# A change to a kernel

A Trainium2 kernel in raw Bass. Each change is traced through the code before it is run; then its result is given, and at the end why.

## The inputs

From the reference program:

~~~python
kernel_name = 'mk_xattn_ffn_d2_seqx_r8_d4d31c'
~~~

The reference program's inputs, by name, type and shape:

~~~text
x: float32 [16, 128, 128]
ctx_1024: float32 [16, 128, 128]
L0_xattn_Wq: float32 [128, 8]
L0_xattn_bq: float32 [8]
L0_xattn_Wout: float32 [128, 128]
L0_xattn_bout: float32 [128]
L0_ffn_fc1_A: float32 [32, 128, 64]
L0_ffn_fc1_B: float32 [32, 64, 512]
L0_ffn_fc2_A: float32 [32, 512, 64]
L0_ffn_fc2_B: float32 [32, 64, 128]
L0_ffn_fc1_logits: float32 [32]
L0_ffn_fc2_logits: float32 [32]
L1_xattn_Wq: float32 [128, 128]
L1_xattn_bq: float32 [128]
L1_xattn_Wk: float32 [128, 128]
L1_xattn_bk: float32 [128]
L1_xattn_Wv: float32 [128, 128]
L1_xattn_bv: float32 [128]
L1_xattn_Wo: float32 [128, 128]
L1_xattn_bo: float32 [128]
L1_ffn_w_r1: float32 [128, 32]
L1_ffn_b_r1: float32 [32]
L1_ffn_w_r2: float32 [32, 8]
L1_ffn_b_r2: float32 [8]
L1_ffn_w_h1: float32 [128, 32]
L1_ffn_b_h1: float32 [32]
L1_ffn_w_h2: float32 [32, 1]
L1_ffn_b_h2: float32 [1]
L1_ffn_expert_w1: float32 [8, 256, 64]
L1_ffn_expert_b1: float32 [8, 64]
L1_ffn_expert_w2: float32 [8, 64, 384]
L1_ffn_expert_b2: float32 [8, 384]
L1_ffn_w_s1: float32 [256, 64]
L1_ffn_b_s1: float32 [64]
L1_ffn_w_s2: float32 [64, 384]
L1_ffn_b_s2: float32 [384]
L1_ffn_shared_weight: float32 []
L1_ffn_w_f1: float32 [128, 256]
L1_ffn_b_f1: float32 [256]
L1_ffn_w_f2: float32 [256, 128]
L1_ffn_b_f2: float32 [128]
L1_ffn_integration_weight: float32 [128]
L1_ffn_mu: float32 [128]
~~~

## The kernel

This version passes the check below. Parts that the changes do not touch are left out, as marked.

~~~python
import numpy as np
import concourse.bass as bass
from concourse import mybir
from contextlib import ExitStack
B, S, D = 16, 128, 128
T = B * S
CH = 512
NCH = T // CH
BPC = CH // S
DH, HEADS = 8, 16
NF = S // 2 + 1
TOPK = int(2 * np.log(256))
PRIM, RANK, FF = 32, 64, 512
KC = PRIM * RANK // 128
FT = FF // 128
E, H, HT = 8, 64, 4
# ... lines 17 to 29 left out
PACK_B = [("ew1", 128, 2 * E * H), ("ws1", 128, 4 * H), ("wq", 128, D),
          ("wf1", 128, 2 * D), ("wh1", 128, 4 * 32), ("wh1f", 128, 32), ("bq", 128, 1),
          ("wr1", 128, 32), ("br1", 32, 1), ("wr2", 33, E), ("bh1", 128, 1),
          ("wh2", 128, 1), ("bh2", 128, 1), ("eb1", 128, HT), ("bs1", 128, 1), ("bf1", 128, 2),
          ("wf2", 128, 2 * D), ("bf2", 128, 1), ("iw", 128, 1), ("mu", 128, 1), ("sw", 128, 1),
          ("tile_expert", 128, HT), ("bias_expert", 128, 1), ("iota", 128, E), ("others", 128, 128),
          ("sel_e", 128, 3), ("bs2", 128, 3)]
PACK_C = [("ew2", 128, HT * 3 * D), ("ws2", 128, 3 * D), ("eb2", 128, 3 * D)]
# ... lines 38 to 43 left out
def build(nc, d_xtok, d_xT, d_ctxT, d_packA, d_packB, d_packC, d_a1, d_b1, d_a2, d_b2, d_out):
    F, BF, U32 = mybir.dt.float32, mybir.dt.bfloat16, mybir.dt.uint32
    FR = mybir.dt.float32r
# ... lines 47 to 52 left out
    with ctx:
        def sb(name, shape, dt=F):
            return ctx.enter_context(nc.sbuf_tensor(name, shape, dt))
        sems = {}
        def sem(name):
            if name not in sems:
                sems[name] = ctx.enter_context(nc.semaphore(name))
            return sems[name]
# ... lines 61 to 63 left out
        xT = sb("xT", [128, T])
        ctxT_at = (nc.sbuf_base + 31) // 32 * 32
        ctxT = sb("ctxT", [128, T])
# ... lines 67 to 70 left out
        a1_f = sb("a1", [128, KC * D])
        b2_at = (nc.sbuf_base + 31) // 32 * 32
        b2_f = sb("b2", [128, KC * D])
        a1 = a1_f[:, :].rearrange("p (k d) -> p k d", k=KC)
# ... lines 75 to 90 left out
        ps = ctx.enter_context(nc.psum_tensor("ps", [128, 8 * CH], F))
# ... lines 92 to 127 left out
        lrs = sb("lrs", [128, 2, BPC])
# ... lines 129 to 131 left out
        zT = zz[:, 2 * CH:4 * CH].rearrange("p (a n) -> p a n", a=2)
        hB = hB_f[:, :].rearrange("p (a f n) -> p a f n", a=2, f=FT)
        att = ring[:, 0:10 * CH].rearrange("p (w a n) -> p w a n", w=5, a=2)
        qT = att[:, 0]
        bqs = sb("bqs", [128, 1])
        bvo = sb("bvo", [128, 1])
        nmax = sb("nmax", [128, 2, BPC])
        nms = sb("nms", [128, 2, BPC])
        prob = att[:, 2].rearrange("p a (b k) -> p a b k", b=BPC)
        psum_ = sb("psum_", [128, 2, BPC])
        prec = sb("prec", [128, 2, BPC])
# ... lines 143 to 149 stand in the diff
        ident_h = nc.alloc_sbuf_tensor_at("ident_h", [128, 128], BF, offset=pA_at + 4 * (colA["sf"][1] // 8 * 8))
        rt = sb("rt", [128, 7, B])
        pq_2 = sb("pq", [128, 2, 2 * BPC])
        sq_2 = sb("sq", [128, 2, 2 * BPC])
        swc = sb("swc", [128, 8])
        cf2 = sb("cf2", [128, 2, B])
        minus_1 = sb("minus_1", [128, 2 * BPC])
        IDX0 = 14 * CH
        idx = ring[:, IDX0:IDX0 + T].bitcast(BF).rearrange("p (c a n) -> p c a n", c=NCH, a=2)
        m72 = xtok_f[:, 0:T // 2].bitcast(BF)
        cb = hB_f[:, :].rearrange("p (c a n) -> p c a n", c=NCH, a=2)
# ... lines 161 to 164 left out
        brem = ctxT[:, 2 * CH:2 * CH + 6 * D]
# ... lines 166 to 168 left out
        vT = a1_f
        hid_f = sb("hid", [128, HT * CH])
        hid = hid_f[:, :].rearrange("p (f n) -> p f n", f=HT)
        hs = wz[:, 2 * CH:3 * CH]
        hsh = sb("hsh", [128, 2, CH], FR)
        hm = (wz[:, 0:2 * CH].rearrange("p (k n) -> p k n", k=2),
              ring[:, IDX0 + T:IDX0 + T + 2 * CH].rearrange("p (k n) -> p k n", k=2))
        hm_even_at = (nc.sbuf_base + 31) // 32 * 32
        hm_even = sb("hm_even", [128, 2, NT, CH], FR)
        packC = nc.alloc_sbuf_tensor_at("packC", [128, nC], F, offset=hm_even_at)[:, :]
        def C(name):
            r, at, n = colC[name]
            return packC[0:r, at:at + n]
        last_w = nc.alloc_sbuf_tensor_at("last_w", [128, 6 * CH], F, offset=hm_even_at)[:, :]\
            .rearrange("p (a k n) -> p a k n", a=2, k=3)
        hm_odd = nc.alloc_sbuf_tensor_at("hm_odd", [128, 2, NT, CH], FR, offset=ring_at)
        ew2_hi = sb("ew2_hi", [128, HT * 3 * D], FR)
# ... lines 186 to 191 stand in the diff
        w1x_hi = placed("w1x_hi", W1C, b2_at)
        w1x_lo = placed("w1x_lo", W1C, pB_at + 4 * colB["ew1"][1])
        x_hi, x_lo = (placed(n, CH, xtok_at + 4 * (2 + i) * CH) for i, n in enumerate(("x_hi", "x_lo")))
        wf1_hi = placed("wf1_hi", 2 * D, b2_at + 4 * (W1C + CH))
        wf1_lo = placed("wf1_lo", 2 * D, pA_at + 4 * (nA - 2 * D))
        wh1_hi = sb("wh1_hi", [128, 128], FR)[:, :]
        wh1_lo = placed("wh1_lo", 128, pB_at + 4 * colB["wh1"][1])
        wh2s = sb("wh2s", [128, 1], FR)
        xn_hi, xn_lo = placed("xn_hi", CH, ctxT_at + 4 * 3 * CH), placed("xn_lo", CH, zz_at + 4 * 2 * CH)
        h1s = placed("h1s", CH, kv_at + 4 * 7 * CH)
        v_hi, v_lo = placed("v_hi", CH, b2_at + 4 * W1C), placed("v_lo", CH, pA_at)
# ... lines 203 to 205 left out
        al = ctxT[:, 0:3 * CH].rearrange("p (k n) -> p k n", k=3)
# ... lines 207 to 209 left out
        rr = ctxT[:, 3 * CH:4 * CH]
        res = xT
        def ck(c):
            return slice(c * CH, (c + 1) * CH)
        ident = A("ident")
        block = ctx.enter_context(nc.Block())
        def hid_bank(s, j):
            if s <= 1:
                return bank[((2, 3), (7, 6))[s][order(s).index(j) % 2]]
            return bank[(6, 7)[j % 2]]
        def order(s):
# ... lines 221 to 228 stand in the diff
            return bank[2 + g % 2][:, 0:VB * VK].rearrange("p (b n) -> p b n", b=VB)
        STEPS = ITER * NCH
        ALPHA, BETA, GATE = 0, 1, 2
        def parts(s):
            return (BETA, GATE) if s < NCH else (BETA, ALPHA, GATE)
        def group(s, i):
            return 2 * s + i if s < NCH else 2 * NCH + 3 * (s - NCH) + i
        def group_of(s, part):
            return group(s, parts(s).index(part))
        def owner(n):
            s = next(r for r in range(STEPS) if n < group(r, len(parts(r))))
            return s, parts(s)[n - group(s, 0)]
        LAST = group(STEPS - 1, 2)
        def group_ps(n):
            at = (n + 1) % 2 * 3 * CH
            return ps[:, at:at + 3 * CH].rearrange("p (k n) -> p k n", k=3)
        HC = CH // 2
        def cut(i):
            return slice(i * HC, (i + 1) * HC)
        def refined(engine, n):
# ... lines 249 to 254 stand in the diff
            for which, c in (("att", t - 1), ("ffn", t + 2), ("rt", t - 2)):
                if 0 <= c < NCH:
                    LN[which, c] = len(LN)
        @block.sync
        def _(sp):
            for dst, src, name in ((pA[:, :], d_packA, "in_A"),
                                   (ctxT[:, 0:T // 2], d_ctxT[:, 0:T // 2], "in_ctx_0"),
                                   (ctxT[:, T // 2:T], d_ctxT[:, T // 2:T], "in_ctx_1"),
                                   (xtok[:, :, :], d_xtok, "in_xtok"), (xT[:, :], d_xT, "in_x"),
                                   (a1[:, :, :], d_a1, "in_a1")):
                sp.dma_start(dst, src).then_inc(sem(name), 16)
            for i in range(4):
                sp.dma_start(b1_piece(i), d_b1[:, i * KP:(i + 1) * KP, :]).then_inc(sem(f"in_b1_{i}"), 16)
            sp.dma_start(b2[:, :, :], d_b2).then_inc(sem("in_b2"), 16)
            for f in range(FT):
                if f:
                    sp.wait_ge(sem("w1_piece"), f)
# ... lines 272 to 277 stand in the diff
            for i in range(2):
                part = slice((NCH - 1) * CH + i * HC, (NCH - 1) * CH + (i + 1) * HC)
                sp.wait_ge(sem("res"), NCH + i)
                sp.dma_start(d_out[:, part], res[:, part]).then_inc(sem("out"), 16)
            sp.wait_ge(sem("out"), 16 * (NCH + 1))
        @block.gpsimd
        def _(pool):
            pool.memset(mhalf[:, :], -0.5).then_inc(sem("mhalf"), 1)
            pool.memset(ones[:, :], 1.0).then_inc(sem("ones"), 1)
            pool.memset(minus_1[:, :], -1.0).then_inc(sem("minus_1"), 1)
            pool.wait_ge(sem("mhalf"), 1)
            pool.wait_ge(sem("veps"), 1)
            pool.tensor_tensor(rstd[:, :], veps[:, :], mhalf[:, :], ALU.pow).then_inc(sem("rstd"), 1)
# ... lines 291 to 299 stand in the diff
            pooled = [0]
            def link(ins):
                pooled[0] += 1
                ins.then_inc(sem("pool_chain"), 1)
                pool.wait_ge(sem("pool_chain"), pooled[0])
            def weigh(c):
                t = slice(c * BPC, (c + 2) * BPC)
                pq, sq = pq_2[:, :, :], sq_2[:, :, :]
                pool.wait_ge(sem("de"), c // 2 + 1)
                pool.wait_ge(sem("first"), c // 2 + 1)
                link(pool.tensor_scalar(pq[:, 1, :], rt[:, 6, t], 1.0, None, ALU.add))
                link(pool.tensor_tensor(pq[:, 0, :], pq[:, 1, :], minus_1[:, :], ALU.pow))
                link(pool.tensor_tensor(pq[:, 1, :], rt[:, 6, t], pq[:, 0, :], ALU.mult))
                link(pool.tensor_scalar(pq, pq, swc[:, 4:5], None, ALU.mult))
                link(pool.tensor_tensor(sq, pq, rt[:, 5, t].unsqueeze(1).to_broadcast([128, 2, 2 * BPC]), ALU.mult))
                link(pool.tensor_tensor(pq, pq, sq, ALU.subtract))
                for k in range(2):
                    pool.tensor_tensor(cf2[:, k, t], sq[:, k, :], pq[:, 1 - k, :], ALU.add)\
                        .then_inc(sem("cf2"), 1)
                pool.wait_ge(sem("cf2"), c + 2)
# ... lines 320 to 329 stand in the diff
            for i, n in enumerate(("log1", "log2")):
                act.activation(lg_e[:, i, :], A(n), ACT.Exp, bias=lg_n[:, i:i + 1],
                               accum_out=lg_n[:, 2 + i:3 + i]).then_inc(sem("lge"), 1)
            act.wait_ge(sem("cw_ps"), 1)
            act.activation(cw[:, :, :], bank[1][0:NF, 0:2 * D].rearrange("p (a d) -> p a d", a=2),
                           ACT.Copy).then_inc(sem("cw"), 1)
            act.wait_ge(sem("wvo_ps"), 1)
            act.activation(A("wv"), bank[6][:, 0:D], ACT.Copy).then_inc(sem("wvo"), 1)
            for g in range(VG):
                b0, nb = g * VB, min(VB, B - g * VB)
                act.wait_ge(sem("v_ps"), g + 1)
                act.wait_ge(sem("k8"), g + 1)
                act.activation(vtok[:, b0:b0 + nb, :], vk_bank(g)[:, 0:nb, 0:D], ACT.Copy)\
                    .then_inc(sem("v"), 1)
            for c in range(NCH):
                act.wait_ge(sem("k_ps"), c + 1)
                act.activation(kT[:, ck(c)], bank[6 + c % 2][:, :], ACT.Identity, bias=A("bk"))\
# ... lines 347 to 349 left out
            act.wait_ge(sem("w1_ps"), 1)
            act.activation(w1[:, :], bank[6][:, :], ACT.Copy).then_inc(sem("w1"), 1)
            act.wait_ge(sem("y_ps"), 1)
            act.activation(yb[:, :], bank[4][:, 0:128], ACT.Identity, bias=A("bout")).then_inc(sem("yb"), 1)
            def ln_evac(which, c, dst):
                act.wait_ge(sem("zt_ps"), LN[which, c] + 1)
                act.activation(dst, bank[6][:, :], ACT.Copy).then_inc(sem("z"), 1)
# ... lines 357 to 371 left out
            def q_evac(c):
# ... lines 373 to 377 left out
                act.activation(qT[:, c % 2, :], bank[5][:, :], ACT.Identity, bias=bqs[:, 0:1], scale=SCALE)\
# ... lines 379 to 387 left out
            def r1_gelu(c):
# ... lines 389 to 391 left out
                act.activation(r1[0:32, c % 2, :], router_bank(c)[0:32, :], ACT.Gelu, bias=W("br1"))\
                    .then_inc(sem("r1"), 1)
            def second_exp(c):
                act.wait_ge(sem("dl"), c // 2 + 1)
                t = slice(c * BPC, (c + 2) * BPC)
                act.activation(rt[:, 6, t], rt[:, 4, t], ACT.Exp).then_inc(sem("de"), 1)
            def expand_evac(c, ba, bb):
                for k in range(2):
                    act.wait_ge(sem("idx_ps"), 2 * c + k + 1)
                    act.activation(idx[:, c, k, :], bank[(ba, bb)[k]][:, :], ACT.Copy)\
                        .then_inc(sem("idx"), 1)
            def weights_evac(c, ba, bb):
                for k in range(2):
                    act.wait_ge(sem("c_ps"), 2 * c + k + 1)
                    act.activation(cb[:, c, k, :], bank[(ba, bb)[k]][:, :], ACT.Copy).then_inc(sem("cb"), 1)
            def hidden_gelus(s, tiles=range(HT + 1)):
                for j in tiles:
                    act.wait_ge(sem("hid_ps"), 5 * s + order(s).index(j) + 1)
                    if j == HT:
                        if s >= 1:
                            act.wait_ge(sem("hsl"), s)
                        act.activation(hs, hid_bank(s, HT), ACT.Gelu, bias=W("bs1")).then_inc(sem("hs"), 1)
                        if s >= 2:
                            act.wait_ge(sem("part_ps"), group(s - 1, 0))
                        act.activation(hsh[:, s % 2, :], hid_bank(s, HT), ACT.Gelu, bias=W("bs1"))\
                            .then_inc(sem("hsu"), 1)
                    else:
                        if s >= 1:
                            act.wait_ge(sem("hm") if j else sem("hlo"), (HT - 1) * (s - 1) + j if j else hlo_at(s - 1, 0))
                        if s == 0 and j == order(0)[0]:
                            act.wait_ge(sem("bp"), 1)
                            act.wait_ge(sem("ew2_lo"), 2)
                        if j == 0:
                            if s >= 2:
                                act.wait_ge(sem("part_ps"), group(s - 1, 0))
                            act.activation(masked(s)[:, 0, 0, :], hid_bank(s, 0), ACT.Gelu,
# ... lines 428 to 433 left out
            act.activation(ew2_hi[:, :], C("ew2"), ACT.Copy).then_inc(sem("ew2_hi"), 1)
            act.activation(ws2_hi[:, :], C("ws2"), ACT.Copy).then_inc(sem("ew2_hi"), 1)
            act.wait_ge(sem("w2_ps"), 1)
            act.activation(w2[:, :, :], bank[7][:, :].rearrange("p (a d) -> p a d", a=FT), ACT.Copy)\
# ... lines 438 to 440 left out
            for t in range(NCH):
# ... lines 442 to 453 left out
                    z_ffn(t + 2)
                if a:
                    exps(t - 1)
                if t == 1:
                    act.wait_ge(sem("in_B"), 16)
                    act.activation(swc[:, 0:1], W("sw"), ACT.Exp, scale=-1.0).then_inc(sem("swe"), 1)
                    act.activation(w1x_hi, pB[:, colB["ew1"][1]:colB["ew1"][1] + W1C], ACT.Copy)\
                        .then_inc(sem("w1x_hi"), 1)
                    act.activation(wf1_hi, W("wf1"), ACT.Copy).then_inc(sem("wf1_hi"), 1)
                    act.activation(wh1_hi, W("wh1"), ACT.Copy).then_inc(sem("wf1_hi"), 1)
                    act.activation(wh2s[:, :], W("wh2"), ACT.Copy).then_inc(sem("wf1_hi"), 1)
# ... lines 465 to 470 stand in the diff
            second_exp(0)
            expand_evac(0, 2, 3)
            hidden_gelus(0, (1, 2))
            ln_evac("rt", 2, xi[:, ck(2)])
            hidden_gelus(0, (0, 3))
            r1_gelu(2)
            hidden_gelus(0, (HT,))
            expand_evac(1, 3, 5)
            hidden_gelus(1, (1,))
            ln_evac("rt", 3, xi[:, ck(3)])
            hidden_gelus(1, (0,))
            r1_gelu(3)
            hidden_gelus(1, (2, 3, HT))
            def state_high(s):
                c = s % NCH
                act.wait_ge(sem("hid_ps"), 5 * s)
                if s >= NCH:
                    act.wait_ge(sem("xi"), c + 1)
                act.activation(x_hi, xi[:, ck(c)], ACT.Copy).then_inc(sem("xhi"), 1)
                if s >= NCH:
                    act.wait_ge(sem("v1"), c + 1)
                    act.activation(v_hi, vT[:, ck(c)], ACT.Copy).then_inc(sem("vhi"), 1)
# ... lines 493 to 506 left out
            def refine2(s):
# ... lines 508 to 510 left out
                act.activation(rr, bank[7], ACT.Identity, bias=bfi[:, 0:1], scale=iwh[:, 0:1])\
                    .then_inc(sem("rr"), 1)
                act.wait_ge(sem("h2_ps"), s + 1)
                act.activation(th, bank[6], ACT.Tanh, bias=bh2h[:, 0:1], scale=0.5)\
                    .then_inc(sem("th"), 1)
            def squashed(s, part):
# ... lines 517 to 519 left out
                if part == BETA:
                    if s >= NCH:
                        act.wait_ge(sem("xi"), s % NCH + 1)
                    else:
                        act.wait_ge(sem("z"), LN["rt", s] + 1)
                    act.activation(ne, xi[:, ck(s % NCH)], ACT.Identity, bias=W("mu"), scale=-1.0)\
                        .then_inc(sem("ne"), 1)
                act.wait_ge(sem("part_ps"), n + 1)
                out = (al, bg[:, 0], bg[:, 1])[part]
                f, scale, bias = (ACT.Softplus, 1.0, W("bs2", BETA, BETA + 1)) if part == BETA else \
                    (ACT.Tanh, 0.5, bs2h[:, part:part + 1])
                act.activation(out[:, 0], group_ps(n)[:, 0], f, scale=scale, bias=bias).then_inc(sem("squash"), 1)
                act.activation(out[:, 1:3], group_ps(n)[:, 1:3], f, scale=scale).then_inc(sem("squash"), 1)
            def last_gate():
                n = group_of(STEPS - 1, GATE)
                for k in range(2):
                    act.wait_ge(sem("stream_ps"), k + 1)
                    act.activation(bg[:, 1, k], group_ps(n)[:, k, :], ACT.Tanh, scale=0.5,
                                   bias=0.0 if k else bs2h[:, GATE:GATE + 1]).then_inc(sem("stream"), 1)
                act.wait_ge(sem("stream_ps"), 3)
                for i in range(2):
                    act.activation(bg[:, 1, 2, cut(i)], group_ps(n)[:, 2, cut(i)], ACT.Tanh, scale=0.5)\
# ... lines 542 to 552 left out
            def last_halt(i):
# ... lines 554 to 556 left out
                act.activation(th[:, cut(i)], bank[4 + i][:, 0:HC], ACT.Tanh, bias=bh2h[:, 0:1], scale=0.5)\
# ... lines 558 to 593 left out
        def _(dve):
# ... lines 595 to 600 left out
            for i, n in enumerate(("log1", "log2")):
# ... lines 602 to 622 left out
            for i in range(2):
                for half in range(2):
                    p = slice(64 * half, 64 * half + 64)
# ... lines 626 to 628 left out
            dve.wait_ge(sem("in_a1"), 16)
            dve.tensor_tensor(a1[:, :, :], a1[:, :, :], wcol[:, 0, :].unsqueeze(2).to_broadcast([128, KC, D]),
                              ALU.mult).then_inc(sem("a1s"), 1)
# ... lines 632 to 637 left out
            link(dve.tensor_tensor(qt[:, 1], qps, qt[:, 0], ALU.subtract))
# ... lines 639 to 646 left out
            for n, (i, j) in enumerate(((0, 0), (1, 1), (0, 1), (1, 0))):
                last = dve.tensor_tensor_reduce(out=junk[:, n, :], in0=fr[:, i, 0, :], in1=fr[:, j, 1, :],
                                                scale=1.0, scalar=0.0, op0=ALU.mult, op1=ALU.add,
# ... lines 650 to 652 left out
            dve.tensor_scalar(red[:, 4:5], red[:, 0:1], red[:, 1:2], A("a1"), ALU.add, ALU.mult)\
                .then_inc(sem("spec"), 1)
            dve.tensor_scalar(red[:, 5:6], red[:, 3:4], red[:, 2:3], A("a1"), ALU.subtract, ALU.mult)\
# ... lines 656 to 672 left out
            link(dve.tensor_tensor_reduce(out=ecor[:, 1, :], in0=ecor[:, 0, :], in1=junk[:, 4, :],
                                          scale=1.0, scalar=0.0, op0=ALU.mult, op1=ALU.add,
                                          accum_out=red[:, 7:8]))
            dve.reciprocal(red[:, 8:9], red[:, 7:8]).then_inc(sem("wspec"), 1)
            for n, name in enumerate(("cf", "sf")):
                dve.tensor_tensor_reduce(out=junk[:, n, :], in0=ecor[:, 1, :], in1=A(name),
                                         scale=1.0, scalar=0.0, op0=ALU.mult, op1=ALU.add,
# ... lines 680 to 689 left out
            dve.scalar_tensor_tensor(ab_f[:, 3, :], vs, wc, ab_f[:, 1, :], ALU.mult, ALU.subtract)\
# ... lines 691 to 696 left out
            for c in range(NCH):
                xv = xT[:, ck(c)].rearrange("p (b h c) -> p b h c", b=BPC, h=HEADS)
# ... lines 699 to 713 left out
            def ln_scale(which, c):
                n = LN[which, c]
                t = bank[n % 2]
                dve.wait_ge(sem("lrs"), n + 1)
                if n >= 2:
                    dve.wait_ge(sem("zt_ps"), n - 1)
                for j in range(BPC):
                    dve.tensor_scalar(ztok[:, n % 2, j, :], t[:, j * D:(j + 1) * D], lmv[:, n % 2, j, 0:1],
                                      lrs[:, n % 2, j:j + 1], ALU.subtract, ALU.mult)\
                        .then_inc(sem("ztok"), 1)
            def ffn_add(c):
                dve.wait_ge(sem("fo_ps"), c + 1)
                dve.tensor_tensor(xT[:, ck(c)], bank[4][:, :], xT[:, ck(c)], ALU.add)\
# ... lines 727 to 745 left out
            def att_add(c):
                dve.wait_ge(sem("o_ps"), c + 1)
                dve.scalar_tensor_tensor(xT[:, ck(c)], bank[7][:, :], bvo[:, 0:1], xT[:, ck(c)],
                                         ALU.add, ALU.add).then_inc(sem("x3"), 1)
            def logits(c):
                t = slice(c * BPC, (c + 1) * BPC)
# ... lines 752 to 754 left out
            def route(c):
                t = slice(c * BPC, (c + 2) * BPC)
# ... lines 757 to 768 left out
                dve.tensor_tensor(rt[:, 4, t], rt[:, 2, t], rt[:, 0, t], ALU.subtract).then_inc(sem("dl"), 1)
# ... lines 770 to 774 left out
                dve.tensor_tensor(rt[:, 5, t], rt[:, 1, t], rt[:, 3, t], ALU.is_lt).then_inc(sem("first"), 1)
            def slot_masks(c):
                dve.wait_ge(sem("idx"), 2 * c + 2)
                for k in range(2):
                    p = slice(64 * k, 64 * k + 64)
                    dve.tensor_scalar(m72[p, ck(c)], idx[p, c, k, :], W("bias_expert")[p], None, ALU.is_equal)\
                        .then_inc(sem("m72"), 1)
            def kept(s, j):
                c = s % NCH
                dve.wait_ge(sem("hid"), hid_at(s, j))
                if j == 1:
                    dve.wait_ge(sem("idx"), 2 * (c + 1))
# ... lines 787 to 811 stand in the diff
                c = s % NCH
                if s >= 1:
                    dve.wait_ge(sem("hid_ps"), 5 * s)
                if s < 2:
                    dve.tensor_copy(x_hi, xi[:, ck(c)]).then_inc(sem("xhi"), 1)
                dve.wait_ge(sem("xhi"), s + 1)
                dve.tensor_tensor(x_lo, xi[:, ck(c)], x_hi.bitcast(F), ALU.subtract).then_inc(sem("xlo"), 1)
                if s >= NCH:
# ... lines 820 to 838 stand in the diff
                dve.tensor_tensor(hsh[64:128, s % 2, :], hs[64:128, :], hsh[64:128, s % 2, :].bitcast(F),
                                  ALU.subtract).then_inc(sem("hsl"), 1)
            ln_stats("ffn", 0)
            ln_scale("ffn", 0)
            def consts():
                dve.wait_ge(sem("in_B"), 16)
                dve.tensor_scalar(bqs[:, :], W("bq"), SCALE, None, ALU.mult).then_inc(sem("bqs"), 1)
                dve.tensor_scalar(iwh[:, :], W("iw"), 0.5, None, ALU.mult).then_inc(sem("consts"), 1)
                dve.tensor_scalar(bfi[:, :], W("bf2"), W("iw"), 0.5, ALU.mult, ALU.mult).then_inc(sem("consts"), 1)
                dve.tensor_scalar(bh2h[:, :], W("bh2"), 0.5, None, ALU.mult).then_inc(sem("consts"), 1)
                dve.tensor_copy(others[:, :], W("others")).then_inc(sem("others"), 1)
                dve.tensor_copy(ident_h[:, :], ident).then_inc(sem("others"), 1)
# ... lines 851 to 857 left out
            def bias_parts():
# ... lines 859 to 861 left out
                link(dve.tensor_tensor(brem[:, 0:3 * D], bias, piece[:, 0, 0:3 * D], ALU.subtract))
                link(dve.tensor_copy(piece[:, 1, 0:3 * D], brem[:, 0:3 * D]))
                link(dve.tensor_tensor(brem[:, 3 * D:6 * D], brem[:, 0:3 * D], piece[:, 1, 0:3 * D],
                                       ALU.subtract))
# ... lines 866 to 869 left out
                dve.scalar_tensor_tensor(bp_e[:, :], piece[:, 2, 0:3 * D], W(sel, 2, 3), bp_e[:, :],
                                         ALU.mult, ALU.add).then_inc(sem("bp"), 1)
            def weights_low():
                dve.wait_ge(sem("ew2_hi"), 2)
                dve.tensor_tensor(ew2_lo[:, :], C("ew2"), ew2_hi[:, :].bitcast(F), ALU.subtract)\
                    .then_inc(sem("ew2_lo"), 1)
                dve.tensor_tensor(ws2_lo[:, :], C("ws2"), ws2_hi[:, :].bitcast(F), ALU.subtract)\
                    .then_inc(sem("ew2_lo"), 1)
# ... lines 878 to 882 left out
            for t in range(NCH):
# ... lines 884 to 899 left out
                if t == 2:
                    shared_share()
                    dve.wait_ge(sem("w1x_hi"), 1)
                    dve.tensor_tensor(w1x_lo, pB[:, colB["ew1"][1]:colB["ew1"][1] + W1C],
                                      w1x_hi.bitcast(F), ALU.subtract).then_inc(sem("w1x_lo"), 1)
                    dve.wait_ge(sem("wf1_hi"), 3)
                    dve.tensor_tensor(wf1_lo, W("wf1"), wf1_hi.bitcast(F), ALU.subtract).then_inc(sem("wf1_lo"), 1)
                    dve.tensor_tensor(wh1_lo, W("wh1"), wh1_hi.bitcast(F), ALU.subtract).then_inc(sem("wf1_lo"), 1)
                    dve.tensor_tensor(wh2s[64:96, :], W("wh2")[64:96, :], wh2s[64:96, :].bitcast(F),
                                      ALU.subtract).then_inc(sem("wf1_lo"), 1)
                if a:
                    att_pt(t - 1)
                if t == 3:
                    dve.wait_ge(sem("z"), LN["rt", 0] + 1)
                    state_split(0)
# ... lines 915 to 923 left out
            slot_masks(0)
            kept(0, 1)
            att_norm(3)
            lower(0, 1)
            kept(0, 2)
            att_pt(3)
            lower(0, 2)
# ... lines 931 to 933 left out
            state_split(1)
            ln_scale("rt", 3)
            slot_masks(1)
            lower(0, 0)
            kept(0, 3)
            lower(0, 3)
            shared_halves(0)
            kept(1, 1)
# ... lines 942 to 944 left out
            def last_factors():
                s, c = STEPS - 1, NCH - 1
                v = vT[:, ck(c)]
                def twice(a):
                    return a.unsqueeze(1).to_broadcast([128, 2, CH])
                dve.wait_ge(sem("part_ps"), group(s - 1, 2) + 1)
# ... lines 951 to 955 left out
            def stepped(s):
                c, it2 = s % NCH, s >= NCH
                x, v = xi[:, ck(c)], vT[:, ck(c)]
# ... lines 959 to 994 left out
            def last_stepped():
                s = STEPS - 1
                x, g = xi[:, ck(s % NCH)], bg[:, 1]
                for k in range(2):
                    dve.wait_ge(sem("stream"), k + 1)
                    link(dve.scalar_tensor_tensor(g[:, k], g[:, k], 1.0, al[:, k], ALU.add, ALU.mult))
                    link(dve.scalar_tensor_tensor(g[:, 0], g[:, k], 0.05, g[:, 0] if k else x, ALU.mult, ALU.add))
                dve.wait_ge(sem("h1_ps"), s)
                for i in range(2):
                    dve.wait_ge(sem("stream"), 3 + i)
                    link(dve.scalar_tensor_tensor(g[:, 2, cut(i)], g[:, 2, cut(i)], 1.0, al[:, 2, cut(i)],
                                                  ALU.add, ALU.mult))
                    dve.scalar_tensor_tensor(xn[:, cut(i)], g[:, 2, cut(i)], 0.05, g[:, 0, cut(i)],
                                             ALU.mult, ALU.add).then_inc(sem("xn"), 1)
            def last_refine():
                c = (NCH - 1) * CH
# ... lines 1011 to 1017 stand in the diff
                    link(dve.scalar_tensor_tensor(rr[:, cut(i)], bank[3 * (1 - i)][:, 0:HC], W("bf2"), th[:, cut(i)],
                                                  ALU.add, ALU.mult))
                    dve.tensor_tensor(res[:, out], xT[:, out], rr[:, cut(i)], ALU.add).then_inc(sem("res"), 1)
            def refine(s):
                c = s % NCH
                dve.wait_ge(sem("rr"), s + 1)
                dve.wait_ge(sem("th"), s + 1)
                link(dve.scalar_tensor_tensor(rr, th, 1.0, rr, ALU.add, ALU.mult))
# ... lines 1026 to 1032 stand in the diff
                if s >= 1:
                    refined(dve, s)
                dve.tensor_copy(xn_hi, xn).then_inc(sem("xnhi"), 1)
                dve.wait_ge(sem("xnhi"), s + 1)
                dve.tensor_tensor(xn_lo, xn, xn_hi.bitcast(F), ALU.subtract).then_inc(sem("xnlo"), 1)
            def halt_low(s):
                dve.wait_ge(sem("h1"), s + 1)
                dve.tensor_tensor(h1s[32:64, :], h1[32:64, :], h1s[32:64, :].bitcast(F), ALU.subtract)\
                    .then_inc(sem("h1lo"), 1)
            for s in range(STEPS):
                if s >= 1:
                    stepped(s - 1)
# ... lines 1045 to 1059 left out
        def _(pe):
            def mm(out, lhsT, rhs, start=True, stop=True):
                return pe.matmul(out, lhsT, rhs, start=start, stop=stop)
# ... lines 1063 to 1071 left out
            for g in range(VG):
# ... lines 1073 to 1077 left out
                for j in range(min(VB, B - g * VB)):
                    b = g * VB + j
                    last = mm(vk_bank(g)[:, j, :], ctxT[:, b * S:(b + 1) * S],
                              pA[:, colA["wv"][1]:colA["wv"][1] + VK])
                last.then_inc(sem("v_ps"), 1)
            for c in range(NCH):
# ... lines 1084 to 1087 left out
                mm(bank[6 + c % 2][:, :], A("wk"), ctxT[:, ck(c)]).then_inc(sem("k_ps"), 1)
            pe.wait_ge(sem("in_x"), 16)
            for b in range(B):
                last = mm(bank[0][:, b * DH:(b + 1) * DH], xT[:, b * S:(b + 1) * S], A("wq8"))
            last.then_inc(sem("q8_ps"), 1)
            def compose_w1(i):
# ... lines 1094 to 1097 left out
                last.then_inc(sem("w1_ps" if i == KC // KP - 1 else "w1_piece"), 1)
            pe.wait_ge(sem("a1s"), 1)
# ... lines 1100 to 1122 left out
            def ln_tok(which, c, ready):
# ... lines 1124 to 1127 left out
                for j in range(BPC):
                    t = c * BPC + j
                    last = pe.transpose(bank[n % 2][:, j * 128:(j + 1) * 128], xT[:, t * 128:(t + 1) * 128],
# ... lines 1131 to 1133 left out
            def busy(n, out):
                for _ in range(n):
                    pe.wait_ge(sem("ew2_hi"), 1)
                    mm(out, ew2_hi[:, 0:D], ew2_hi[:, 0:CH])
            def ln_zt(which, c):
# ... lines 1139 to 1143 left out
                busy(FILL.get((which, c), 0), bank[6])
# ... lines 1145 to 1192 left out
            def router1(c):
# ... lines 1194 to 1197 left out
                mm(router_bank(c)[0:32, :], W("wr1"), xi[:, ck(c)]).then_inc(sem("r1_ps"), 1)
            def router2(c):
                pe.wait_ge(sem("r1"), c + 1)
                for j in range(BPC):
                    last = mm(router_bank(c)[:, j * E:(j + 1) * E], r1[:, c % 2, j * 128:(j + 1) * 128], W("wr2"))
# ... lines 1203 to 1220 left out
            def hidden(s, tiles=range(HT + 1)):
# ... lines 1222 to 1226 left out
                for j in tiles:
                    o, wd = (j * 128, E * H) if j < HT else (2 * E * H, 2 * H)
                    at = order(s).index(j)
                    if at >= 2:
                        pe.wait_ge(sem("hid"), HT * s + at - 1)
# ... lines 1232 to 1242 left out
                    out, w = hid_bank(s, j), slice(o, o + 128)
                    if j == 0:
                        pe.wait_ge(sem("others"), 1)
                        pe.wait_ge(sem("m72"), 2 * (c + 1))
                        mm(out, others[:, :], m72[:, ck(c)], stop=False)
# ... lines 1248 to 1250 left out
                    if it2:
                        w = slice(o + wd, o + wd + 128)
# ... lines 1253 to 1270 left out
            for t in range(NCH):
# ... lines 1272 to 1274 left out
                if t == 2:
                    pe.wait_ge(sem("r1one"), 1)
# ... lines 1277 to 1322 left out
            hidden(0, (HT,))
            router2(2)
            ln_tok("rt", 3, "x3")
            pe.wait_ge(sem("hid"), HT)
            expand(1, 3, 5)
            pe.wait_ge(sem("bp"), 1)
            pe.wait_ge(sem("ew2_lo"), 2)
            def controls(s, part, before=None, between={}):
                c = s % NCH
                n = group_of(s, part)
                o = slice(part * D, (part + 1) * D)
                sh, lo, hi = (bank[3 * ((n + 1) % 2) + k] for k in range(3))
                top, bot = slice(0, 64), slice(64, 128)
                m = masked(s)
                h = hsh[:, s % 2, :]
                rows_last = part == BETA
                def weights(w, j):
                    return w[:, j * 3 * D + part * D:j * 3 * D + (part + 1) * D]
# ... lines 1341 to 1345 left out
                def row_tiles(first):
                    pe.wait_ge(sem("m72"), 2 * (c + 1))
                    pe.wait_ge(sem("hsl"), s + 1)
                    pe.wait_ge(sem("hlo"), hlo_at(s, 0))
                    w_hi, w_lo = weights(ew2_hi, 0), weights(ew2_lo, 0)
                    mm(lo, bp_e[top, o], m72[top, ck(c)], start=first, stop=False)
                    mm(hi, bp_e[bot, o], m72[bot, ck(c)], start=first, stop=False)
                    mm(lo, w_hi[top, :], m[top, 0, 0, :], start=False, stop=False)
                    mm(hi, w_hi[bot, :], m[bot, 0, 0, :], start=False, stop=False)
                    mm(lo, w_lo[top, :], m[top, 0, 0, :], start=False, stop=False)
                    mm(hi, w_lo[bot, :], m[bot, 0, 0, :], start=False, stop=False)
                    mm(lo, w_hi[top, :], m[top, 1, 0, :], start=False, stop=not first)
                    mm(hi, w_hi[bot, :], m[bot, 1, 0, :], start=False, stop=not first)
# ... lines 1359 to 1361 left out
                    pe.wait_ge(sem("lg"), 3)
                elif n == 1:
                    pe.wait_ge(sem("hsu"), 1)
                    pe.wait_ge(sem("lg"), 4)
                else:
                    pe.wait_ge(sem("squash"), 2 * (n - 1))
                if not rows_last:
                    row_tiles(True)
                    if before:
                        before()
                    shared(False)
                for i in (1, 3, 5, 2, 4, 6) if n == LAST else range(1, NT):
# ... lines 1374 to 1383 stand in the diff
                        last.then_inc(sem("stream_ps"), 1)
                if rows_last:
                    shared(True)
                    last = row_tiles(False)
                if n != LAST:
                    last.then_inc(sem("part_ps"), 1)
            def refine_a(s):
                pe.wait_ge(sem("wf1_lo"), 3)
                pe.wait_ge(sem("xnlo"), s + 1)
                for j in range(2):
                    w = slice(j * 128, (j + 1) * 128)
                    if s >= 1:
# ... lines 1396 to 1408 left out
            def refine_b(s):
                pe.wait_ge(sem("fhg"), 2 * s + 2)
                pe.wait_ge(sem("h1lo"), s + 1)
                if s + 3 < STEPS:
                    pe.wait_ge(sem("hid"), HT * (s + 4))
# ... lines 1414 to 1420 left out
            for s in range(STEPS):
# ... lines 1422 to 1425 left out
                if s == 0:
                    def next_hidden():
# ... lines 1428 to 1433 left out
                        hidden(1, (3, HT))
                    def weights_0():
                        pe.wait_ge(sem("hid"), 2 * HT)
# ... lines 1437 to 1444 left out
                def expand_3():
                    pe.wait_ge(sem("hid"), 3 * HT)
# ... lines 1447 to 1462 left out
                controls(s, BETA, between={1: {2: expand_3, 5: weights_1}, 2: {3: weights_2, 6: weights_3}}.get(s, {}))
# ... lines 1464 to 1468 left out
            for k in range(4):
                mm(bank[3], ew2_hi[:, 0:D], masked(STEPS - 1)[:, 0, 1, :])
            for i in range(2):
                pe.wait_ge(sem("xn"), STEPS + i)
                for k, w in enumerate((W("wh1f"), W("wf1", 0, 128), W("wf1", 128, 256))):
# ... lines 1474 to 1485 left out
def kernel(**inputs):
# ... lines 1487 to 1499 left out
    shape_only = {"cl": np.cos(ang).T, "sl": np.sin(ang).T, "cf": np.cos(ang), "sf": np.sin(ang),
# ... lines 1501 to 1504 left out
              "tile_expert": np.repeat(np.array(ORDER).reshape(HT, 2).T - E, H, axis=0),
# ... lines 1506 to 1519 left out
    parts.update(
# ... lines 1521 to 1531 left out
        ew2=x("expert_w2")[order].reshape(HT, 128, 3 * D).transpose(1, 0, 2).reshape(128, -1),
# ... lines 1533 to 1544 left out
    arrays = {
        "xtok": np.ascontiguousarray(g["x"].transpose(1, 0, 2)),
        "xT": np.ascontiguousarray(g["x"].transpose(2, 0, 1).reshape(D, T)),
        "ctxT": np.ascontiguousarray(g["ctx_1024"].transpose(2, 0, 1).reshape(D, T)),
# ... lines 1549 to 1563 left out
~~~

## The check

Each version is built for the chip and then run in the instruction-level simulator with its race detector on. The run must end, and the outputs must be finite and agree with the reference within bounds. A version can fail by a data race, a semaphore race, a deadlock, NaN or inf, wrong values, a read of memory that it has not written, or a refusal by the build. The simulator fills memory that was never written with NaN and refuses most reads of bytes that still belong to an earlier tile.

## Change 1, to the kernel above

~~~diff
--- before.py
+++ after.py
@@ -143,7 +143,7 @@
         pn = att[:, 3].rearrange("p a (b k) -> p a b k", b=BPC)
         pT = att[:, 4].rearrange("p a (b k) -> p a b k", b=BPC)
         xi = sb("xi", [128, T])
-        r1 = ctxT[0:33, 0:2 * CH].rearrange("p (a n) -> p a n", a=2)
+        r1 = a1_f[0:33, 0:2 * CH].rearrange("p (a n) -> p a n", a=2)
         lg = sb("lg", [128, B, E])
         eq_2 = sb("eq", [128, 2 * BPC, E])
         tif = sb("tif", [128, B, 2], BF)
@@ -186,6 +186,8 @@
         ew2_lo = sb("ew2_lo", [128, HT * 3 * D], FR)
         ws2_hi = sb("ws2_hi", [128, 3 * D], FR)
         ws2_lo = sb("ws2_lo", [128, 3 * D], FR)
+        ew2_neg, ew2_low_neg = (nc.alloc_sbuf_tensor_at(n, [128, 2 * 3 * D], FR, offset=ctxT_at + 4 * i * 6 * D)
+                                for i, n in enumerate(("ew2_neg", "ew2_low_neg")))
         W1C = 2 * E * H + 4 * H
         def placed(name, cols, at):
             return nc.alloc_sbuf_tensor_at(name, [128, cols], FR, offset=at)[:, :]
@@ -221,8 +223,20 @@
             return {0: (1, 2, 0, 3, HT), 1: (1, 0, 2, 3, HT)}.get(s, tuple(range(HT + 1)))
         def hid_at(s, j):
             return HT * s + order(s).index(j) + 1
+        MOVED = (1, 2, 3)
+        def lowered(s):
+            return {0: (1, 2, 0, 3), 1: (1, 0)}.get(s, (0, 1) if s in MOVED else (0, 1, 2, 3))
         def hlo_at(s, j):
-            return HT * s + ((3, 1, 2, 4)[j] if s == 0 else j + 1)
+            return sum(len(lowered(r)) for r in range(s)) + lowered(s).index(j) + 1
+        def hhi_at(s, j):
+            return (HT - 1) * s + ((2, 1, 3) if s in MOVED else (1, 2, 3)).index(j) + 1
+        def negated(s, j):
+            return s in MOVED and j >= 2
+        def low_ready(engine, s, j):
+            if negated(s, j):
+                engine.wait_ge(sem(f"hlo_{j}"), 16 * (MOVED.index(s) + 1))
+            else:
+                engine.wait_ge(sem("hlo"), hlo_at(s, j))
         def router_bank(c):
             return bank[1] if c == NCH - 1 else bank[4]
         def vk_bank(g):
@@ -249,6 +263,10 @@
             engine.wait_ge(sem("xi") if n <= NCH else sem("res"), n if n <= NCH else n - NCH)
         def masked(s):
             return hm_odd if s % 2 else hm_even
+        def high_of(s, j):
+            return masked(s)[:, 0, 2 * j - 1:2 * j + 1, :]
+        def low_of(s, j):
+            return masked(s)[:, 1, 2 * j - 1:2 * j + 1, :]
         SLOTS = NCH + 2
         LN = {("ffn", 0): 0, ("ffn", 1): 1}
         for t in range(SLOTS):
@@ -272,6 +290,10 @@
                 sp.dma_start(a2_piece(f), d_a2[:, :, f * 128:(f + 1) * 128]).then_inc(sem(f"in_a2_{f}"), 16)
             sp.dma_start(pB[:, :], d_packB).then_inc(sem("in_B"), 16)
             sp.dma_start(packC, d_packC).then_inc(sem("in_C"), 16)
+            for s in MOVED:
+                for j in (2, 3):
+                    sp.wait_ge(sem("hhi"), hhi_at(s, j))
+                    sp.dma_start(low_of(s, j).bitcast(F), high_of(s, j).bitcast(F)).then_inc(sem(f"low_{j}"), 16)
             for c in range(NCH - 1):
                 sp.wait_ge(sem("res"), c + 1)
                 sp.dma_start(d_out[:, ck(c)], res[:, ck(c)]).then_inc(sem("out"), 16)
@@ -291,9 +313,12 @@
             pool.wait_ge(sem("rstd"), 1)
             pool.wait_ge(sem("v_ps"), VG)
             pool.wait_ge(sem("k_ps"), NCH)
-            pool.memset(r1[32:33, :, :], 1.0).then_inc(sem("r1one"), 1)
-            pool.wait_ge(sem("r1one"), 1)
             for n in range(3 * NCH):
+                if n == 2:
+                    pool.wait_ge(sem("w1_ps"), 1)
+                    pool.wait_ge(sem("lrs"), 2)
+                    pool.memset(r1[32:33, :, :], 1.0).then_inc(sem("r1one"), 1)
+                    pool.wait_ge(sem("r1one"), 1)
                 pool.wait_ge(sem("lve"), n + 1)
                 pool.tensor_tensor(lrs[:, n % 2, :], lve[:, n % 2, :], mhalf[:, 0:BPC], ALU.pow)\
                     .then_inc(sem("lrs"), 1)
@@ -320,10 +345,17 @@
             pool.wait_ge(sem("minus_1"), 1)
             pool.wait_ge(sem("share"), 1)
             weigh(0)
-            weigh(2)
+            for n, s in enumerate(MOVED):
+                for j in (2, 3):
+                    pool.wait_ge(sem(f"low_{j}"), 16 * (n + 1))
+                    pool.dma_start(low_of(s, j), hm[j % 2], accum_op=ALU.add).then_inc(sem(f"hlo_{j}"), 16)
+                if s == 1:
+                    weigh(2)
             for s in range(NCH):
                 pool.wait_ge(sem("xi"), s + 1)
-                pool.dma_start(xT[:, ck(s)], xi[:, ck(s)], accum_op=ALU.add).then_inc(sem(f"xsum_{s}"), 16)
+                if s:
+                    pool.wait_ge(sem("xsum"), 16 * s)
+                pool.dma_start(xT[:, ck(s)], xi[:, ck(s)], accum_op=ALU.add).then_inc(sem("xsum"), 16)
         @block.scalar
         def _(act):
             act.wait_ge(sem("lgn"), 2)
@@ -465,6 +497,12 @@
                 if q:
                     ln_evac("rt", t - 2, xi[:, ck(t - 2)])
                     r1_gelu(t - 2)
+                if t == 2:
+                    act.wait_ge(sem("bp"), 1)
+                    act.wait_ge(sem("ew2_lo"), 2)
+                    for out, w in ((ew2_neg, ew2_hi), (ew2_low_neg, ew2_lo)):
+                        act.activation(out[:, :], w[:, 2 * 3 * D:].bitcast(F), ACT.Copy, scale=-1.0)\
+                            .then_inc(sem("ew2_neg"), 1)
             z_att(3)
             q_evac(3)
             exps(3)
@@ -787,25 +825,30 @@
                 if j == 3:
                     dve.wait_ge(sem("hlo"), hlo_at(s, 1))
                 elif s >= 1:
-                    dve.wait_ge(sem("hlo"), HT * s - (j - 1))
+                    low_ready(dve, s - 1, 2 if j == 2 else 3)
                 dve.scalar_tensor_tensor(hm[j % 2], idx[:, c, :, :], W("tile_expert", j, j + 1),
                                          hid[:, j, :].unsqueeze(1).to_broadcast([128, 2, CH]),
                                          ALU.is_equal, ALU.mult).then_inc(sem("hm"), 1)
+            def high(s, j):
+                if s >= 2:
+                    dve.wait_ge(sem("part_ps"), group(s - 1, 0))
+                dve.wait_ge(sem("hm"), (HT - 1) * s + j)
+                if negated(s, j):
+                    dve.tensor_scalar(high_of(s, j), hm[j % 2], -1.0, None, ALU.mult).then_inc(sem("hhi"), 1)
+                else:
+                    dve.tensor_copy(high_of(s, j), hm[j % 2]).then_inc(sem("hhi"), 1)
             def lower(s, j):
-                out = masked(s)
-                if j == 0:
+                if j:
+                    high(s, j)
+                    dve.wait_ge(sem("hhi"), hhi_at(s, j))
+                    dve.tensor_tensor(low_of(s, j), hm[j % 2], high_of(s, j).bitcast(F), ALU.subtract)\
+                        .then_inc(sem("hlo"), 1)
+                else:
+                    if s >= 2:
+                        dve.wait_ge(sem("part_ps"), group(s - 1, 0))
                     dve.wait_ge(sem("hid"), hid_at(s, 0))
                     dve.wait_ge(sem("hhi_0"), s + 1)
-                    if s >= 2:
-                        dve.wait_ge(sem("part_ps"), group(s - 1, 0))
-                if j:
-                    i = slice(2 * j - 1, 2 * j + 1)
-                    dve.wait_ge(sem("hm"), (HT - 1) * s + j)
-                    dve.tensor_copy(out[:, 0, i, :], hm[j % 2]).then_inc(sem("hhi"), 1)
-                    dve.wait_ge(sem("hhi"), (HT - 1) * s + j)
-                    dve.tensor_tensor(out[:, 1, i, :], hm[j % 2], out[:, 0, i, :].bitcast(F), ALU.subtract)\
-                        .then_inc(sem("hlo"), 1)
-                else:
+                    out = masked(s)
                     dve.tensor_tensor(out[:, 1, 0, :], hid[:, 0, :], out[:, 0, 0, :].bitcast(F), ALU.subtract)\
                         .then_inc(sem("hlo"), 1)
             def state_split(s):
@@ -820,19 +863,35 @@
                     dve.wait_ge(sem("vhi"), c + 1)
                     dve.tensor_tensor(v_lo, vT[:, ck(c)], v_hi.bitcast(F), ALU.subtract).then_inc(sem("vlo"), 1)
             def hidden_masked(s, next_state):
-                if s >= 2:
-                    kept(s, 1)
+                if s == 1:
+                    kept(s, 2)
+                    high(s, 2)
+                    lower(s, 1)
+                    kept(s, 3)
+                    high(s, 3)
+                    lower(s, 0)
+                    state_split(s + 1)
+                    slot_masks(s + 1)
+                    shared_halves(s)
+                    return
+                kept(s, 1)
                 kept(s, 2)
+                if s in MOVED:
+                    high(s, 2)
                 if next_state:
                     state_split(s + 1)
                 lower(s, 0)
                 lower(s, 1)
                 kept(s, 3)
-                lower(s, 2)
+                if s in MOVED:
+                    high(s, 3)
+                else:
+                    lower(s, 2)
                 if s <= 2:
                     slot_masks(s + 1)
                 shared_halves(s)
-                lower(s, 3)
+                if s not in MOVED:
+                    lower(s, 3)
             def shared_halves(s):
                 dve.wait_ge(sem("hs"), s + 1)
                 dve.wait_ge(sem("hsu"), s + 1)
@@ -1011,7 +1070,7 @@
                 for i in range(2):
                     dve.wait_ge(sem("lth"), i + 1)
                     link(dve.tensor_scalar(th[:, cut(i)], th[:, cut(i)], 1.0, iwh[:, 0:1], ALU.add, ALU.mult))
-                dve.wait_ge(sem(f"xsum_{NCH - 1}"), 16)
+                dve.wait_ge(sem("xsum"), 16 * NCH)
                 for i in range(2):
                     out = slice(c + i * HC, c + (i + 1) * HC)
                     dve.wait_ge(sem("lf2_ps"), i + 1)
@@ -1026,7 +1085,7 @@
                 if s < NCH:
                     dve.tensor_tensor(xi[:, ck(c)], xi[:, ck(c)], rr, ALU.add).then_inc(sem("xi"), 1)
                 else:
-                    dve.wait_ge(sem(f"xsum_{c}"), 16)
+                    dve.wait_ge(sem("xsum"), 16 * (c + 1))
                     dve.tensor_tensor(res[:, ck(c)], xT[:, ck(c)], rr, ALU.add).then_inc(sem("res"), 1)
             def state_next_split(s):
                 dve.wait_ge(sem("xn"), s + 1)
@@ -1374,10 +1433,15 @@
                     j, k = TILES[i]
                     if i in between:
                         between[i]()
-                    pe.wait_ge(sem("hlo"), hlo_at(s, j))
+                    low_ready(pe, s, j)
                     out = hi if k else lo
-                    mm(out, weights(ew2_hi, j), m[:, 0, i, :], start=rows_last and j == 1, stop=False)
-                    mm(out, weights(ew2_lo, j), m[:, 0, i, :], start=False, stop=False)
+                    if negated(s, j):
+                        pe.wait_ge(sem("ew2_neg"), 2)
+                        w_hi, w_lo = weights(ew2_neg, j - 2), weights(ew2_low_neg, j - 2)
+                    else:
+                        w_hi, w_lo = weights(ew2_hi, j), weights(ew2_lo, j)
+                    mm(out, w_hi, m[:, 0, i, :], start=rows_last and j == 1, stop=False)
+                    mm(out, w_lo, m[:, 0, i, :], start=False, stop=False)
                     last = mm(out, weights(ew2_hi, j), m[:, 1, i, :], start=False,
                               stop=not rows_last and j == HT - 1)
                     if n == LAST and j == HT - 1:
~~~

### Trace

1. Hunks in order.
 - `r1` moves from `ctxT` to `a1_f`, columns 0..1023 of partitions 0..32.
 - `ew2_neg` and `ew2_low_neg` are placed on `ctxT`, columns 0..767 and 768..1535.
 - `MOVED`, `lowered`, `hlo_at`, `hhi_at`, `negated`, `low_ready`, `high_of` and `low_of` are new or rewritten.
 - SP gains six copies of a high part into a low part, on `low_2`/`low_3`.
 - Pool's memset of `r1` moves to trip n == 2. Pool gains six accumulating DMAs on `hlo_2`/`hlo_3`, `weigh(2)` moves, and `xsum_{s}` becomes `xsum`.
 - ACT writes the two negated weights at t == 2.
 - DVE splits `lower` into `high` and `lower` and reorders `hidden_masked`. The `xsum` waits change.
 - PE uses `low_ready` and the negated weights.

2. `r1` on `a1_f`: who else holds columns 0..1023? `a1` is loaded by DMA, scaled by DVE (`a1s`) and read by `compose_w1`, whose last matmul raises `w1_ps`. Pool now has `pool.wait_ge(sem("w1_ps"), 1)` before the memset. ACT waits on `w1_ps` long before `r1_gelu`. PE still waits on `r1one` at t == 2. The removed Pool waits moved with the memset, and `lrs` 2 is Pool's own earlier work. This end is ordered.

3. The far end: `vT = a1_f`, so `vT[:, ck(0)]` and `ck(1)` overlay the two `r1` slots. Slot 0 is last read by `router2(2)`, printed before the `controls` loop. `stepped(0)` would consume squashes of `part_ps` raised after it, and the Trainium skill states on its TensorE page that matmuls complete in program order. Slot 1 is last read by `router2(3)`, whose call is not printed, and the body of `stepped` is left out. The route it feeds gives the weights used by `weights_2` in `controls(2, BETA)`, and `next_hidden` inside step 0 is its natural place. No printed line puts it after `controls(1)`.

4. `ew2_neg` on `ctxT`: the k and v matmuls read `ctxT`, and ACT has waited on all of `v_ps` and `k_ps` earlier in its stream. `brem` covers columns 1024..1791 and overlaps `ew2_low_neg`; ACT waits `bp` >= 1 first, which the final `bp_e` write raises. `al` covers 0..1535, and its printed ACT write is the ALPHA squash, first at s = 4. That waits `part_ps` of a group after `controls(3)`, the last user of the negated weights. `rr` and `xn_hi` begin at column 1536. Lines 203 to 205, lines 207 to 209 and most of `stepped`, which may use this region, are left out.

5. Is the new ACT wait at t == 2 a cycle? It needs `bp` and `ew2_lo`, both from DVE. `ew2_hi` is written by ACT before the loop, so `weights_low` can run early. The calls of `bias_parts` and `weights_low` are in left-out DVE lines. If they came only after DVE's loop, DVE's `att_pt(2)` would need ACT's t = 3 softmax and the two would block. If they come by t == 2, nothing blocks. The printed lines do not decide it; this is the largest open point.

6. Counts on `hlo`. s = 0: `(1, 2, 0, 3)` matches DVE's prologue `lower(0,1)`, `(0,2)`, `(0,0)`, `(0,3)`: 1..4. s = 1: `(1, 0)` matches `lower(s, 1)` then `lower(s, 0)`: 5, 6. s = 2: 0, 1 give 7, 8. s = 3: 9, 10. s = 4 in the general path: 0, 1, 2, 3 give 11..14. All agree.

7. Counts on `hhi`. s = 1 runs `high(1,2)`, then `high(1,1)` within `lower`, then `high(1,3)`: 4, 5, 6; `(2, 1, 3).index` gives the same. For s = 2, 3 the order is 2, 1, 3 too. At s = 4 it is 1, 2, 3: 13..15. SP's waits 4, 6, 7, 9, 10, 12 are met in that order.

8. Reuse of `hm`. `kept(1,1)` waits for `hlo_at(0,3)` = 4, and `kept(1,2)` for 2. `kept(1,3)` waits for 5, which is `lower(1,1)`, issued just before. `kept(2,2)` waits `hlo_2` >= 16 and `kept(2,1)` waits `hlo_3` >= 16, so the accumulating DMAs have read `hm`. `kept(4,2)` waits for 48. `high(s, j)` waits on `hm`, covering the same-engine read after write that the skill's VectorE page warns of.

9. Do two DMAs share a semaphore in flight? The DMA page warns of partial counts mixing. SP's second `low_2` copy needs `hhi` 7, so `hm` of step 2, so `hlo_2` >= 16, which Pool issued only after `low_2` >= 16. The second `hlo_2` follows the first likewise. `xsum` has `pool.wait_ge(sem("xsum"), 16 * s)` between DMAs. Every wait has one set of increments that meets it.

10. The accumulate. The SP copy puts minus the high part into the low part; Pool waits for its full 16 and then adds `hm`. The result is `hm` minus its rounding, positive as the third matmul needs with `ew2_hi`. The first two use negated weights times a negated high part, so signs cancel. `w[:, 2 * 3 * D:]` is 768 columns, and `weights(ew2_neg, j - 2)` reaches columns 0..767. The low destination is float32r while `hm` is handled as float32. The DMA page says that such a destination casts and ties both cast and accumulate to GpSimd, where this DMA is issued. The Trainium skill does not say whether the cast precedes the add; if it did, the low part would vanish to rounding size.

11. Overwrites of the masked buffers. `high(3, j)` and so SP's copy into `hm_odd` wait `part_ps` >= group(2,0) = 4, which covers both groups of step 1. At s = 1, `high(1,2)` now runs before `state_split(2)`, over ring columns 3..5 × CH, old attention storage. `kept(1,2)` waits on `hid` 7, whose PE producer follows the attention matmuls in the stream.

12. Progress of the new chain. PE at step 1 waits `hlo_2` >= 16; DVE reaches `high(1,2)` without needing that PE wait. Pool reaches the loop after `weigh(0)`. `weigh(2)` runs after step 1's DMAs, while its `cf2` is first used by `weights_2` in `controls(2)`. `kept(2, j)` needs only step 1's DMAs, so `weigh(2)` does not hold it. The sums into `xT` now start after step 3's DMAs and are needed only at s >= 4. No cycle appears.

13. Weighing: every printed count, sign and reuse holds. The open points are the position of `bias_parts` against ACT's t == 2 wait, hidden aliases on `ctxT` and `a1_f`, and the cast in the accumulate. The riskiest access is Pool's accumulating write into `low_of`, closed against the SP copy by `pool.wait_ge(sem(f"low_{j}"), 16 * (n + 1))` and against PE by `low_ready(pe, s, j)`. The version is forecast to pass, with a hang as the likeliest alternative.

Verdict before the run: it passes the check (chance of passing: 71 in 100).

### Result

The version passed the check.

## Why change 1 passed

A near version failed with a data race:

~~~text
RaceCondition: Single-core race (core 0)
WRITE(a1) without proper synchronization with prior op WRITE(a1) which is DVE instruction #48, but this WRITE is only synchronized with DVE instructions through #42.
Prior Instruction I-884 : DVE TensorTensor wait:S[in_a1]>=16 out=[dt.float32@a1_set:[[2048, 128], [1, 2048]]] in=[dt.float32@a1_set:[[2048, 128], [1, 2048]], dt.float32@wcol_set:[[32, 128], [1, 16], [0, 128]]] op=AluOpType.mult  update:S[a1s]++1
Current Instruction I-124 :  PL Memset wait:S[k_ps]>=4 out=[dt.float32@a1_set+65536:[[2048, 1], [1, 1024]]] mode=Const constant=1065353216  update:S[r1one]++1
  Fi
~~~

From that version to this one:

~~~diff
--- before.py
+++ after.py
@@ -230,5 +230,5 @@
             return sum(len(lowered(r)) for r in range(s)) + lowered(s).index(j) + 1
         def hhi_at(s, j):
-            return (HT - 1) * s + {1: (2, 3, 1), 2: (2, 1, 3), 3: (2, 1, 3)}.get(s, (1, 2, 3)).index(j) + 1
+            return (HT - 1) * s + ((2, 1, 3) if s in MOVED else (1, 2, 3)).index(j) + 1
         def negated(s, j):
             return s in MOVED and j >= 2
@@ -314,7 +314,10 @@
             pool.wait_ge(sem("v_ps"), VG)
             pool.wait_ge(sem("k_ps"), NCH)
-            pool.memset(r1[32:33, :, :], 1.0).then_inc(sem("r1one"), 1)
-            pool.wait_ge(sem("r1one"), 1)
             for n in range(3 * NCH):
+                if n == 2:
+                    pool.wait_ge(sem("w1_ps"), 1)
+                    pool.wait_ge(sem("lrs"), 2)
+                    pool.memset(r1[32:33, :, :], 1.0).then_inc(sem("r1one"), 1)
+                    pool.wait_ge(sem("r1one"), 1)
                 pool.wait_ge(sem("lve"), n + 1)
                 pool.tensor_tensor(lrs[:, n % 2, :], lve[:, n % 2, :], mhalf[:, 0:BPC], ALU.pow)\
~~~

The easiest break was the new home of `r1`. Moving it to `a1_f[0:33, 0:2 * CH]` puts Pool's constant row on bytes that still serve as `a1`: DMA fills them, DVE scales them in place with `.then_inc(sem("a1s"), 1)`, and `compose_w1` follows on PE.

The near version kept the memset behind `k_ps`. Its message names Pool `I-124`, a Memset with `wait:S[k_ps]>=4`, against DVE `I-884`, the scaling that updates `S[a1s]`. The Pool write was ordered with DVE only through #42, while the prior write was #48. The offset `a1_set+65536` is 32 × 2048, so partition 32, with 1024 elements: exactly `r1[32:33, :, :]`.

This version puts `pool.wait_ge(sem("w1_ps"), 1)` before the memset, at `n == 2`. PE waits `a1s` before composing, and the last composing matmul raises `w1_ps`, so the scaling is finished by then. The calls of `compose_w1` stand in left-out lines. PE's `pe.wait_ge(sem("r1one"), 1)` at `t == 2` still guards the consumer.

The first hunk of that diff is a second repair, which the message does not concern. The near `hhi_at` gives `high(1, 1)` the count 6, but DVE issues it as the fifth `hhi` increment. `lower(1, 1)` would then have waited for `high(1, 3)`, which comes later in DVE's own stream.

The deciding rule, two writes of the same bytes must be ordered, comes from the message. The Trainium skill's overview agrees that engines run in parallel and order each other only by semaphores. A run of either version on a chip: not run.

The trace in hindsight. The forecast was right. Step 2 decided the race, and step 7 recounted the `hhi` order that the near version had wrong. Step 2 asked who else holds columns 0..1023 of `a1_f` and closed the memset with `w1_ps`, the line the near version lacked. Step 13 ranked the accumulating write as riskiest, while the near run failed at the memset. In the simulator the pass settles the open doubts: step 5's wait on `bp` and `ew2_lo` at `t == 2` does not block, step 10's accumulate into float32r gives values within bounds, and the reuse in steps 3 and 4 raises no race. Steps 3, 4, 5 and 11 leaned on left-out lines; step 3's place for `router2(3)` was a guess.

To carry over. When a change moves a buffer onto bytes that an earlier stage still writes or reads, check that the first write under the new name, a constant memset included, waits for the end of that stage and not for the old place's last reader.
